# A change to a kernel

A Trainium2 kernel in raw Bass. Each change is traced through the code before it is run; then its result is given, and at the end why.

## The inputs

From the reference program:

~~~python
kernel_name = 'mk_macaron_d1_jaxref_r8_1a96ea'
~~~

The reference program's inputs, by name, type and shape:

~~~text
L0_attn_x: float32 [2, 1024, 128]
L0_attn_W_dkv: float32 [128, 32]
L0_attn_W_uk: float32 [32, 512]
L0_attn_W_uv: float32 [32, 512]
L0_attn_W_dq: float32 [128, 64]
L0_attn_W_uq: float32 [64, 512]
L0_attn_W_qr: float32 [64, 256]
L0_attn_W_kr: float32 [128, 32]
L0_attn_W_out: float32 [512, 128]
L0_attn_idx_wq: float32 [128, 256]
L0_attn_idx_wk: float32 [128, 64]
L0_attn_idx_w: float32 [4]
L0_attn_raw_delta: float32 [16]
L0_ffn_w_qkv: float32 [128, 384]
L0_ffn_w_o: float32 [128, 128]
L0_ffn_g1: float32 [128]
L0_ffn_b1: float32 [128]
L0_ffn_wg: float32 [128, 8]
L0_ffn_w1: float32 [8, 128, 512]
L0_ffn_bb1: float32 [8, 512]
L0_ffn_w2: float32 [8, 512, 128]
L0_ffn_bb2: float32 [8, 128]
L0_ffn_g2: float32 [128]
L0_ffn_b2: float32 [128]
~~~

## The kernel

This version passes the check below. Parts that the changes do not touch are left out, as marked.

~~~python
from contextlib import ExitStack
import numpy as np
import concourse.bass as bass
from concourse import mybir
F32 = mybir.dt.float32
BF16 = mybir.dt.bfloat16
F32R = mybir.dt.float32r
U32 = mybir.dt.uint32
F16 = mybir.dt.float16
ALU = mybir.AluOpType
ACT = mybir.ActivationFunctionType
AX_X = mybir.AxisListType.X
P = 128
B, L, D = 2, 1024, 128
TOK = B * L
NT = TOK // P
TB = L // P
BANK = 512
NG = TOK // BANK
H, HD = 16, 8
PAIRS = B * H // 2
E, F = 8, 512
FC = F // P
FFN_EPS = 1e-5
NEG = -1.0e30
PARTS = 2
STRIP = 32
VW = HD + 1
TILE = 64
PRODS = PARTS * PARTS * HD
MAXROWS = 3
ROWS = PRODS + MAXROWS
RING = 4
NH, DH, DC, DCQ, DR = 8, 64, 32, 64, 32
NIH = 4
LW, KTS = 64, 96
NSEL = KTS - LW
HALF = DR // 2
BT = 16
NB = B * L // BT
GB = BT // 4
PHASES = B * TB // 2
PER = NB // PHASES
GR = 6
OHR = 8
SHIFT = 4
AHEAD = 5
OHPARTS = 3
ROWKV = 2 * DR + DC
ROWG = ROWKV + DC
SCALE2 = float((DH + DR) ** -0.5)
def far_tile(q):
    return q // 4 * TB + 4 + q % 4
def near_tile(q):
    return q // 4 * TB + 3 - q % 4
def place(i):
    q, r = divmod(i, PER)
    far = (r // 2) % 2 == 0
    return q, far, (far_tile if far else near_tile)(q), 2 * (r // 4) + r % 2
def position(d):
    q, k = divmod(d, 8)
    return q * PER + 4 * (k // 2) + k % 2
def chunks(tile, k):
    tt = tile % TB
    return tt + (1 if k >= 4 or tt == 0 else 0)
def onehots():
    units = []
    for i in range(NB):
        q, far, tile, k = place(i)
        if not far:
            units += [(i, c) for c in range(chunks(tile, k))]
    return units
def tile_of(s):
    return (near_tile if s % 2 else far_tile)(s // 2)
def scores_of(s):
    return tile_of(s) % TB * P + LW
def index_units():
    units = []
    for q in range(PHASES):
        base = PER * (q - 1) - SHIFT
        for half in range(2):
            units += [(base - 5 + 2 * half + h // 2, 2 * q, half, h) for h in range(NIH)]
        units += [(base + 4 + h // 2, 2 * q + 1, 0, h) for h in range(NIH)]
        units += [(base + 7, 2 * q, None, None)]
    return sorted(units, key=lambda u: u[0])
def select_steps():
    steps = []
    for q in range(PHASES):
        base = PER * (q - 1) - SHIFT
        steps += [(base - 3, 2 * q, "add0"), (base - 1, 2 * q, "add1")]
        steps += [(base + x // 2, 2 * q, x) for x in range(11)] + [(base + 6, 2 * q, "out")]
        steps += [(base + 6, 2 * q + 1, "add0")]
        steps += [(base + 7 + x // 2, 2 * q + 1, x) for x in range(11)] + [(base + 13, 2 * q + 1, "out")]
    return sorted(steps, key=lambda u: u[0])
ONEHOTS = onehots()
OH_AT = {i: [n for n, u in enumerate(ONEHOTS) if u[0] == i] for i in range(NB)}
INDEX = index_units()
IX_AT = {u[1:]: v for v, u in enumerate(INDEX)}
SCORED = [v for v, u in enumerate(INDEX) if u[2] is not None]
STEPS = select_steps()
QORDER = [1, 3, 4, 6, 0, 2, 5, 7]
QPLACE = [QORDER.index(t) for t in range(TB)]
MSLOTS = 5
# ... lines 104 to 107 left out
UNITS = len(PASS1)
GROUPS = [(0, 1), (2, 3), (4, 5), (6, 7), (8,)]
GROUP_OF = [g for u in range(UNITS) for g, us in enumerate(GROUPS) if u in us]
EARLY = 4
HALFWAY = 5
S_RING = 3
PT_RING = 6
TOTAL = UNITS * PAIRS
def first_block(g, kc):
    return [t >= kc for t in QORDER[4 * g:4 * g + 4]].index(True)
def places(u):
    at, out = 0, []
    for g, kc in PASS2[u]:
        p = first_block(g, kc)
        out.append((g, kc, p, at))
        at += 4 - p
    assert at == 4
    return out
def diagonals(u):
    return [at for g, kc, p, at in places(u) if QORDER[4 * g + p] == kc]
CUT = [u for u in range(UNITS) if diagonals(u)]
VSIZE = (2 * TB - 1) * VW + STRIP
ROW_LOADS = 16 * (2 * 3 + 1)
ARENA = 36992 * 4
def constants():
    f = np.float32
    q, k = np.arange(P)[:, None], np.arange(P)[None, :]
    sel = LW + np.arange(NSEL)[None, :]
    override = sel > q
    sign = np.where(np.arange(P) % DR < HALF, -1.0, 1.0)[:, None]
    c = {"ident": np.eye(P),
         "mask_qk": np.where(k > q, NEG, 0.0),
         "iota8": np.broadcast_to(np.arange(E), (P, E)),
         "nonlocal": np.where(k <= q, 3e38, -3e38),
         "keep": np.where(override, 0.0, 1.0),
         "fill": np.where(override, np.broadcast_to(sel, (P, NSEL)), 0.0),
         "key": np.arange(P)[:, None] + P * np.arange(4)[None, :],
         "swap": np.eye(P)[np.arange(P) ^ HALF],
         "sign": sign}
    return {n: np.ascontiguousarray(v.astype(f)) for n, v in c.items()}
def block_masks():
    g, h, t = (a.reshape(-1, 1) for a in np.meshgrid(np.arange(BT // 4), np.arange(NH), np.arange(4), indexing="ij"))
    k, tok = np.arange(P)[None, :], 4 * g + t
    own = np.where(k // NSEL == t, 0.0, -NEG)
    valid = [(k >= 16 * r + tok + 1) & (k <= 16 * r + tok + LW) for r in range(4)] + [np.broadcast_to(k >= LW, (P, P))]
    return np.ascontiguousarray(np.concatenate([np.concatenate([np.where(v, 0.0, -NEG), own], 1) for v in valid], 1).astype(np.float32))
def rotations():
    theta = (1.0 / np.float32(10000.0) ** (np.float32(2.0) * np.arange(HALF, dtype=np.float32) / np.float32(DR))).astype(np.float32)
    th = np.tile(theta.astype(np.float64), P // HALF)[:, None]
    t = np.arange(L)
    sign = np.where(np.arange(P) % DR < HALF, -1.0, 1.0)[:, None]
    tabs = []
    for pos in (t, np.where(t < LW, t, 2 * t - (LW - 1))):
        a = pos[None, :] * th
        tabs += [np.cos(a), sign * np.sin(a)]
    return np.ascontiguousarray(np.stack(tabs, 1).astype(np.float32))
def const_layout():
    at, off = {}, 0
    for n, v in constants().items():
        at[n] = (off, v.shape[1])
        off += v.shape[1]
    return at, off
def build(nc, ins, const_ap, rot_ap, mask_ap, out):
    at, width = const_layout()
    ffn = {n[7:]: a for n, a in ins.items() if n.startswith("L0_ffn_")}
    attn = {n[8:]: a for n, a in ins.items() if n.startswith("L0_attn_")}
    q_rows = nc.dram_tensor("q_rows", (PAIRS, 2, PARTS, HD, L), F32, kind="Internal").ap()
    k_rows = nc.dram_tensor("k_rows", (PAIRS, 2, HD, PARTS, L), F32, kind="Internal").ap()
    zero_rows = nc.dram_tensor("zero_rows", (MAXROWS, L), F32, kind="Internal").ap()
    wt_rows = nc.dram_tensor("wt_rows", (E, TOK), F32, kind="Internal").ap()
    kv_rows = nc.dram_tensor("kv_rows", (B * L, ROWG), F32, kind="Internal").ap()
    idx_rows = nc.dram_tensor("idx_rows", (PHASES, P * NSEL), F16, kind="Internal").ap()
    with ExitStack() as ctx:
        def sb(name, shape, dt=F32):
            return ctx.enter_context(nc.sbuf_tensor(name, shape, dt))
        def sem(name):
            return ctx.enter_context(nc.semaphore(name))
        twin = [ctx.enter_context(nc.psum_tensor(f"twin{i}", [P, 2 * BANK], F32)) for i in range(4)]
        bank = [twin[i // 2][:, i % 2 * BANK:(i % 2 + 1) * BANK] for i in range(8)]
        const = sb("const", [P, width])
        def cst(name):
            o, n = at[name]
            return const[:, o:o + n]
        ident = cst("ident")
        ident_b = sb("ident_b", [P, P], BF16)
        mask_qk = sb("mask_qk_b", [P, 4, P], BF16)
        X = sb("X", [P, NT, D])
        XN = sb("XN", [P, NT, D])
        XT = sb("XT", [P, TOK])
        ATT = sb("ATT", [P, NT, D])
        ACC = ATT[:, :, :].rearrange("p t d -> p (t d)")
        HN = sb("HN", [P, NT, D])
        stats = sb("stats", [P, NT, 6])
        mv = sb("mv", [P, NT, 2])
        vareps = sb("vareps", [P, NT])
        rstd = sb("rstd", [P, NT])
        neghalf = sb("neghalf", [P, NT])
        w_qkv = sb("w_qkv", [P, 3 * D])
        w_o = sb("w_o", [P, D])
        wg = sb("wg", [P, E])
        gains = sb("gains", [P, 4, D])
# ... lines 209 to 212 left out
        WKV = sb("WKV", [P, 2 * DR + DC])
        WIQ = sb("WIQ", [P, NIH * DH])
        WIK = sb("WIK", [P, 2 * DH])
        WDQ = sb("WDQ", [P, DCQ])
        WQR = sb("WQR", [DCQ, NH * DR])
        AQ = sb("AQ", [DCQ, NH * DC])
        MO = sb("MO", [P, NH * DC // P, D])
        idx_w = sb("idx_w", [P, NIH])
        delta_col = sb("delta_col", [P, 6])
        RT = sb("RT", [P, NSEL])
# ... lines 223 to 232 left out
        IDX = sb("IDX", [P, PHASES, P // 4], U32)
        arena_at = -(-nc.sbuf_base // 32) * 32
        arena = sb("arena", [P, ARENA // 4])
        views = {}
        def view(part, shape, dt=F32, rows=P):
            n = int(np.prod(shape)) * (2 if dt == BF16 else 4) // 4
            off = views.get(part, 0)
# ... lines 240 to 255 left out
        XR = [view("experts", (TOK,), F32R) for part in range(2)]
        W1R = [[view("experts", (F,), F32R) for part in range(2)] for i in range(2)]
        W2R = [[view("experts", (FC, D), F32R) for part in range(2)] for i in range(2)]
        WT = view("experts", (TOK,), rows=E)
        WB = [view("experts", (TOK,)) for i in range(2)]
        YW = [view("experts", (BANK,)) for i in range(2)]
        VA = view("ffn", (PAIRS, 2, TB, VW))
        QB = [view("ffn", (L,), F32R) for i in range(RING)]
        KB = [view("ffn", (L,), F32R) for i in range(RING)]
        VS = [view("ffn", (VSIZE,)) for i in range(RING)]
        OT = view("ffn", (BANK,))
        PT = [view("ffn", (2, BANK)) for i in range(PT_RING)]
# ... lines 268 to 270 left out
        MB = view("ffn", (P,), BF16)
        MT = view("ffn", (P,))
# ... lines 273 to 276 left out
        QALL = view("sel", (NH, TOK))
        OA = QALL[0:DC]
        RAW = QALL.rearrange("p h t -> p (h t)")
        ROT = QALL[:, NH // 2:, L:]
        CQ = QALL[0:DCQ, NH // 2:NH // 2 + 2, 0:L]
        KL = view("sel", (B, LW + L))
        KVS = view("sel", (NT, ROWG))
        KV64 = view("sel", (NT, DC))
        views["sel2"] = views["tab"] = views["sel"]
        QT = [view("sel", (L,)) for i in range(2)]
        TAB = [view("tab", (8, P), BF16) for part in range(OHPARTS)]
        views["oax"] = views["sel"]
        QI = view("sel", (2, TOK))
        OAX = view("oax", (NH * DC // P, TOK))
        KI = view("sel", (TOK,))
        RLS = view("sel", (4, BANK))
        RL = [RLS[:, i, :] for i in range(4)]
        MASKF = RLS.rearrange("p a n -> p (a n)")[:, 0:5 * 2 * P]
        SC = [view("sel", (L,)) for i in range(2)]
        T1 = SC[0]
        WOUT = SC[1][:, 0:4 * D].rearrange("p (j d) -> p j d", d=D)
        UQT = SC[1][:, 4 * D:6 * D].rearrange("p (j d) -> p j d", d=DCQ)
        UKT = SC[1][:, 6 * D:7 * D].rearrange("p (j d) -> p j d", d=DC)
        UVT = SC[1][:, 7 * D:8 * D].rearrange("p (j d) -> p j d", d=DC)
        G = [view("sel", (GB, ROWG)) for i in range(GR)]
# ... lines 302 to 304 left out
        MU, QRD, QRL = ([t[:, i * L:(i + 1) * L] for i in range(2)] for t in (ATTf, HNf, XNf))
        OH = [XNf.bitcast(BF16)[:, i * BANK:(i + 1) * BANK] for i in range(OHR)]
        REST = XNf[:, 0:8 * P].rearrange("p (t n) -> p t n", n=P)
        GTS = [HNf[:, i * BANK:(i + 1) * BANK] for i in range(3)]
        PTS = [ATTf[:, i * 3 * P:(i + 1) * 3 * P] for i in range(2)]
        PB = [ATTf[:, 6 * P + i * 2 * P:6 * P + (i + 1) * 2 * P] for i in range(3)]
        QS = [ATTf[:, 3 * BANK + i * 2 * P:3 * BANK + (i + 1) * 2 * P] for i in range(2)]
        IDXB = XT[:, :].bitcast(F16)
# ... lines 313 to 322 left out
        setup_done, filled, masks_ready = sem("setup_done"), sem("filled"), sem("masks_ready")
# ... lines 324 to 331 left out
        s1_done, max_done, top_ready, mb_ready, mt_done, mt_ready, maxrow_loaded = (sem(n) for n in ("s1_done", "max_done", "top_ready", "mb_ready", "mt_done", "mt_ready", "maxrow_loaded"))
# ... lines 333 to 381 left out
        def sp_maxrows(sp, c, it, buf):
            sp.wait_ge(mt_ready, PAIRS * c + it + 1)
            for s in range(2):
                r, j = TILE * s + PRODS, s * MAXROWS * TB
                sp.dma_start(QB[buf][r:r + MAXROWS, :].bitcast(F32).rearrange("r (t q) -> r t q", q=P),
                             MT[j:j + MAXROWS * TB, :]).then_inc(maxrow_loaded, 16)
        def sp_spill(sp, c, b):
            sp.wait_ge(low_done, 8 * c + 8 // B * (b + 1))
            pairs, t = slice(b * (PAIRS // B), (b + 1) * (PAIRS // B)), slice(b * L, (b + 1) * L)
            for r in range(PARTS):
                sp.dma_start(q_rows[pairs, :, r].rearrange("j s d t -> (j s) d t"), qparts[:, r, t].bitcast(F32)).then_inc(rows_spilled[b], 16)
            sp.dma_start(k_rows[pairs].rearrange("j s d r t -> (j s d) r t"), kparts[:, :, t].bitcast(F32)).then_inc(rows_spilled[b], 16)
        def sp_expert(sp, c, e, buf):
            if not isinstance(e, int):
                sp.wait_ge(split_done, E * c + e - 1)
            w1e = w1_d[e] if isinstance(e, int) else w1_d[bass.ds(e, 1)].rearrange("a d f -> (a d) f")
            w2e = w2_d[e] if isinstance(e, int) else w2_d[bass.ds(e, 1)].rearrange("a p c d -> p (a c) d")
            sp.dma_start(W1[buf], w1e).then_inc(ew_loaded[buf], 16)
            sp.dma_start(W2[buf], w2e).then_inc(ew_loaded[buf], 16)
        def sp_weights(sp, c, e, buf):
            if not isinstance(e, int):
                sp.wait_ge(acc_done, ACC0 + NG * E * c + NG * (e - 1))
            row = wt_rows[e:e + 1] if isinstance(e, int) else wt_rows[bass.ds(e, 1)]
            sp.dma_start(WB[buf], row.rearrange("a t -> (a t)").partition_broadcast(P)).then_inc(wb_loaded[buf], 16)
        def sp_ffn(sp, c):
# ... lines 407 to 410 left out
            if c == 0:
                sp.wait_ge(zeroed, 1)
                sp.dma_start(zero_rows, PT[0][0:MAXROWS, :, :].rearrange("p s n -> p (s n)")).then_inc(zero_stored, 16)
            sp_spill(sp, c, 0)
            sp.wait_ge(zero_stored, 16)
# ... lines 416 to 438 left out
        def sp_sel_loads(sp):
            sp.wait_ge(w_loaded, 16 * 10)
            for dst, src in ((WKV[:, 0:DR], attn["W_kr"]), (WKV[:, DR:DR + HALF], attn["W_kr"][:, HALF:]),
                             (WKV[:, DR + HALF:2 * DR], attn["W_kr"][:, 0:HALF]), (WKV[:, 2 * DR:], attn["W_dkv"]),
                             (WIQ[:, :], attn["idx_wq"]), (WIK[:, 0:DH], attn["idx_wk"]), (WIK[:, DH:], attn["idx_wk"]),
                             (WDQ[:, :], attn["W_dq"]), (WQR[:, :], attn["W_qr"]),
                             (idx_w[:, :], attn["idx_w"].partition_broadcast(P))):
                sp.dma_start(dst, src).then_inc(sel_w_loaded, 16)
            for x in range(P // HALF):
                sp.dma_start(delta_col[x * HALF:(x + 1) * HALF, 0:1], attn["raw_delta"].rearrange("(i a) -> i a", a=1)).then_inc(delta_loaded, 16)
            sp.dma_start(bb1[:, :, :], ffn["bb1"].rearrange("e (f p) -> p e f", p=P), allow_slow_non_contiguous=True).then_inc(bb1_loaded, 16)
        def sp_near(sp, q):
            sp.wait_ge(near_ready, q + 1)
            sp.dma_start(idx_rows[q:q + 1].rearrange("a (p k) -> p (a k)", k=NSEL), bidh[:, q % 2, :]).then_inc(idx_stored, 16)
            sp.wait_ge(idx_stored, 16 * (q + 1))
            if q == 0:
                sp.wait_ge(cq_ready, 4)
            for half in range(2):
                if q:
                    sp.wait_ge(oh_ready, len([i for i, c in ONEHOTS if i < q * PER - PER // 2 * (1 - half)]))
                k = slice(half * 4 * BANK, (half + 1) * 4 * BANK)
                sp.dma_start(IDXB[:, k], idx_rows[q][k].partition_broadcast(P)).then_inc(idxb_loaded[half], 16)
        def sp_moved(sp, q):
            sp.wait_ge(oa_ready, 4 * (q + 1))
            for tile in (far_tile(q), near_tile(q)):
                t = slice(tile * P, (tile + 1) * P)
                for h in range(NH):
                    sp.dma_start(OAX[h % 4 * DC:(h % 4 + 1) * DC, h // 4, t], OA[:, h, t]).then_inc(oa_moved[q // 4], 16)
# ... lines 467 to 506 left out
        def pool_rstd(pool, n):
            for k in range(2):
                h = slice(k * NT // 2, (k + 1) * NT // 2)
                pool.wait_ge(var_ready, 2 * n + k + 1)
                pool.tensor_tensor(rstd[:, h], vareps[:, h], neghalf[:, h], ALU.pow).then_inc(rstd_ready, 1)
# ... lines 512 to 524 left out
        def pool_fill(pool, c):
            pool.memset(VA[:, :, :, :, HD:VW], 1.0)
            if c == 0:
                pool.memset(PT[0][0:MAXROWS, :, :], 0.0).then_inc(zeroed, 1)
            pool.wait_ge(xn_ready, NG * (2 * c + 1))
            pool.memset(MB.bitcast(F32), 0.0)
# ... lines 531 to 539 left out
        def pool_maxrows(pool, c, it):
# ... lines 541 to 546 left out
            if not isinstance(turned_before, int) or turned_before:
                pool.wait_ge(mt_done, turned_before)
            pool.tensor_scalar(parts[0], rowmax[:, :, :], -1.0, None, ALU.mult)
            pool.tensor_scalar(maxrest[:, :, :], rowmax[:, :, :], -1.0, None, ALU.mult)
# ... lines 551 to 569 left out
        def pool_step(pool, c, b, it, buf, left, visit):
            for u in range(HALFWAY, UNITS):
                pool_cut(pool, c, it, buf, u)
            if left >= 1:
                for u in range(HALFWAY):
                    pool_cut(pool, c, it + 1, (buf + 1) % RING, u)
            if left >= 2:
                pool_maxrows(pool, c, it + 2)
# ... lines 578 to 605 left out
        def pe_turn(pe, tile, n, ready, base):
            for g in range(NG):
                pe.wait_ge(ready, base + g + 1)
                for t in range(4):
                    m = pe.transpose(bank[g][:, t * P:(t + 1) * P], tile(4 * g + t), ident)
                m.then_inc(turned, 1)
        def pe_pass1(pe, c, it, buf, u, visit, slot):
            n = PAIRS * c + it
            if u == 0:
                pe.wait_ge(rows_loaded[buf], ROW_LOADS * (PAIRS // RING * c + visit + 1))
            at = 0
            for j, (qt, k0, blocks) in enumerate(PASS1[u]):
                for s in range(2):
                    r = slice(TILE * s, TILE * (s + 1))
                    q = QPLACE[qt]
                    m = pe.matmul(bank[2 * slot + s][:, at * P:(at + blocks) * P], QB[buf][r, q * P:(q + 1) * P],
                                  KB[buf][r, k0 * P:(k0 + blocks) * P], start=(j == 0), stop=True, skip_group_check=True)
                at += blocks
            if PASS1[u][0][0] == PASS1[u][0][1]:
                for s in range(2):
                    m = pe.matmul(bank[2 * slot + s][:, :], ident_b[:, :], mask_qk[:, :, :].rearrange("p a q -> p (a q)"),
                                  start=False, stop=True, skip_group_check=True)
            m.then_inc(s1_done, 1)
        def pe_maxrows(pe, c, it):
            n = PAIRS * c + it
            pe.wait_ge(att_done, ATT0 + n - 1)
            pe.wait_ge(mb_ready, n + 1)
            pe.transpose(bank[7][:, :].bitcast(BF16)[:, 0:P], MB, ident_b[:, :]).then_inc(mt_done, 1)
        def pe_scores(pe, c, it, buf, u, left):
            n = PAIRS * c + it
            m = UNITS * it + u
            if u == 0:
                pe.wait_ge(maxrow_loaded, 32 * n + 32)
            if left >= 2:
                pe.wait_ge(max_done, MAX0 + TOTAL * c + m + UNITS + EARLY - 1)
            else:
                pe.wait_ge(max_done, MAX0 + TOTAL * c + min(m + UNITS + EARLY - 1, TOTAL))
                pe.wait_ge(exp_done, EXP0 + TOTAL * c + m - S_RING + 1)
            slot = 2 * u % S_RING
            for j, (g, kc, p, at) in enumerate(places(u)):
                for s in range(2):
                    r = slice(TILE * s, TILE * (s + 1))
                    x = pe.matmul(bank[2 * slot + s][:, at * P:(at + 4 - p) * P], KB[buf][r, kc * P:(kc + 1) * P],
                                  QB[buf][r, (4 * g + p) * P:(4 * g + 4) * P], start=(j == 0), stop=True, skip_group_check=True)
            x.then_inc(st_done, 1)
        def pe_next(pe, c, it, buf, m, u, visit):
            pe.wait_ge(exp_done, EXP0 + TOTAL * c + m)
            pe_pass1(pe, c, it, buf, u, visit, (2 * ((u + HALFWAY) % UNITS) + 1) % S_RING)
        def pe_values(pe, c, it, buf, group):
# ... lines 655 to 658 left out
                pe.wait_ge(exp_done, EXP0 + UNITS * n + GROUPS[group][-1] + 1)
            pe.wait_ge(cut_done, len(CUT) * n + len([u for u in CUT if u <= GROUPS[group][-1]]))
            for u in GROUPS[group]:
                for g, kc, p, at in places(u):
                    for s in range(2):
                        r = (2 * s + g) * STRIP
                        v = (s * TB + kc) * VW
                        m = pe.matmul(bank[6][r:r + STRIP, p * P:], VS[buf][:, v:v + STRIP],
                                      PT[(UNITS * buf + u) % PT_RING][:, s, at * P:(at + 4 - p) * P], start=(kc == 0), stop=True,
                                      skip_group_check=True)
            m.then_inc(pv_done, 1)
        def pe_outputs(pe, c, it):
            pe.wait_ge(att_done, ATT0 + PAIRS * c + it)
            pe.wait_ge(ot_ready, OT0 + PAIRS * c + it + 1)
            for t in range(4):
                m = pe.transpose(bank[7][:, t * P:(t + 1) * P], OT[:, t * P:(t + 1) * P], ident)
            m.then_inc(o_turned, 1)
        def pe_step(pe, c, b, it, buf, left, visit):
            two, one = (buf + 2) % RING, (buf + 1) % RING
            for u in range(HALFWAY, UNITS):
                pe_scores(pe, c, it, buf, u, left)
                if left >= 2:
                    pe_next(pe, c, it + 2, two, UNITS * it + u, u - HALFWAY, visit + (buf + 2) // RING)
                if u == HALFWAY:
                    pe_values(pe, c, it, buf, 1)
                if u == HALFWAY + 1 and left >= 1:
                    pe_maxrows(pe, c, it + 1)
                if u == HALFWAY + 2:
                    pe_values(pe, c, it, buf, 2)
                if u == HALFWAY + 3:
                    pe_values(pe, c, it, buf, 3)
            if left == 0:
                pe_values(pe, c, it, buf, 4)
                pe_outputs(pe, c, it)
                return
            for u in range(HALFWAY):
                pe_scores(pe, c, it + 1, one, u, left)
                if left >= 2:
                    pe_next(pe, c, it + 2, two, UNITS * (it + 1) + u, u + EARLY, visit + (buf + 2) // RING)
                if u == 0:
                    pe_values(pe, c, it, buf, 4)
                if u == 2:
                    pe_outputs(pe, c, it)
                if u == 4:
                    pe_values(pe, c, it + 1, one, 0)
        def pe_ffn(pe, c):
# ... lines 705 to 720 left out
            for g in range(NG):
# ... lines 722 to 724 left out
                m.then_inc(v_done, 1)
            pe.wait_ge(masks_ready, 1)
            pe.wait_ge(va_ready, NG * (c + 1))
            pe.wait_ge(low_done, 8 * (c + 1))
# ... lines 729 to 759 left out
            for gq in range(NG):
                pe.wait_ge(wt_ready, NG * c + gq + 1)
                pe.matmul(bank[4 + gq][:, :], bb2[:, :], WT[:, gq * BANK:(gq + 1) * BANK], start=True, stop=True).then_inc(b2_done, 1)
            pe.wait_ge(acc0_ready, NG * (c + 1))
            pe.wait_ge(xr2_ready, NG * (c + 1))
# ... lines 765 to 770 left out
        def run_experts(eng, expert, c):
            with eng.Fori(0, E // 2 - 1) as i:
                for k in range(2):
                    expert(eng, c, i * 2 + k, k, i, False)
            for k in range(2):
                expert(eng, c, E - 2 + k, k, E // 2 - 1, k == 1)
        def run_steps(eng, step, c):
            per = PAIRS // B // RING
            for b in range(B):
                n = per - (b == B - 1)
                with eng.Fori(0, n) as i:
                    for k in range(RING):
                        step(eng, c, b, i * RING + b * (PAIRS // B) + k, k, PAIRS, i + b * per)
            for k in range(RING):
                step(eng, c, B - 1, PAIRS - RING + k, k, RING - 1 - k, B * per - 1)
# ... lines 786 to 807 left out
        def pe_sel(pe):
# ... lines 809 to 829 left out
            for n in range(8):
                pe.matmul(bank[n][:, :], WIQ[:, (n % 2) * P:(n % 2 + 1) * P], XT[:, (n // 2) * BANK:(n // 2 + 1) * BANK],
                          start=True, stop=True).then_inc(qi_done, 1)
            for n in range(4):
                pe.wait_ge(qi_ready, n + 1)
                pe.matmul(bank[n][:, :], WIK[:, :], XT[:, n * BANK:(n + 1) * BANK], start=True, stop=True).then_inc(ki_done, 1)
            for q in range(4):
                pe.wait_ge(qi_ready, 5 + q)
# ... lines 838 to 845 left out
            for n in range(4):
                if n >= 2:
                    pe.wait_ge(kv_ready, n - 1)
                pe.matmul(bank[2 + n][0:ROWKV, :], WKV[:, :], XT[:, n * BANK:(n + 1) * BANK], start=True, stop=True).then_inc(kt_done, 1)
            for n in range(4):
                if n < 2:
                    pe.wait_ge(kv_ready, 3 + n)
                else:
                    pe.wait_ge(cq_ready, n - 1)
                pe.matmul(bank[6 + n % 2][0:DCQ, :], WDQ[:, :], XT[:, n * BANK:(n + 1) * BANK], start=True, stop=True).then_inc(cq_done, 1)
            pe_index(pe, INDEX[IX_AT[0, None, None]])
            pe.wait_ge(cq_ready, 4)
# ... lines 858 to 901 left out
        def pe_raw_queries(pe, n):
            g, b = n // B, n % B
            for half in range(2):
                blk = slice(half * BANK, (half + 1) * BANK)
                if n >= 1:
                    pe.wait_ge(qt_ready, 2 * (n - 1) + half + 1)
                pe.matmul(bank[2 + half][:, :], AQ[:, g * P:(g + 1) * P], CQ[:, b, blk], start=True, stop=True).then_inc(qt_done, 1)
                if n >= 1:
                    pe.wait_ge(mu_ready, 2 * (n - 1) + half + 1)
                pe.matmul(bank[6 + half][:, :], WQR[:, g * P:(g + 1) * P], CQ[:, b, blk], start=True, stop=True).then_inc(mu_done, 1)
        def pe_index(pe, unit):
            _, s, half, h = unit
# ... lines 914 to 917 left out
            if half is None:
                pe.wait_ge(far_ready, s // 2 + 1)
                pe.transpose(o[0:NSEL, 0:P], bidf[:, s // 2 % 2, :], ident).then_inc(ix_done, 1)
                return
            tile = tile_of(s)
# ... lines 923 to 925 left out
            pe.matmul(o[:, 0:hi - lo], QI[r, h // 2, tile * P:(tile + 1) * P], KI[r, b * L + lo:b * L + hi],
                      start=True, stop=True).then_inc(ix_done, 1)
        def pe_keys(pe, x):
            q, far, tile, k = place(x)
# ... lines 930 to 945 left out
        def pe_scored(pe, x):
# ... lines 947 to 958 left out
            v = 4 if tile % TB == 0 and k < 4 else k % 4
            pe.matmul(o[:, 0:2 * P], ident_b[:, :], maskb[:, v, :], start=False, stop=True, skip_group_check=True).then_inc(s_done, 1)
        def pe_turned(pe, x):
            q, far, tile, k = place(x)
            pe.wait_ge(pn_ready, x + 1)
            if x >= 1:
                pe.wait_ge(pts_ready, x)
            for part in range(2):
                m = pe.transpose(bank[6][:, part * P:(part + 1) * P], PB[x % 3][:, part * P:(part + 1) * P], ident)
            if not far:
                for g in range(GB):
                    m = pe.transpose(bank[6][:, 2 * P + g * DC:2 * P + (g + 1) * DC],
                                     GTS[x % 3][2 * DR:ROWKV, g * P:(g + 1) * P], ident[2 * DR:ROWKV, 2 * DR:ROWKV])
            m.then_inc(tp_done, 1)
# ... lines 973 to 986 left out
        def act_turn(act, n, gain=None, bias=None):
            for g in range(NG):
                act.wait_ge(turned, NG * n + g + 1)
                dst = XT[:, g * BANK:(g + 1) * BANK]
                if gain is None:
                    m = act.activation(dst, bank[g][:, :], ACT.Copy)
                else:
                    m = act.activation(dst, bank[g][:, :], ACT.Identity, scale=gain, bias=bias)
                m.then_inc(xt_ready, 1)
        def act_exp(act, c, it, buf, u):
            n = PAIRS * c + it
            act.wait_ge(st_done, UNITS * n + u + 1)
            old = u - PT_RING
            act.wait_ge(pv_done, PV0 + len(GROUPS) * (n if old >= 0 else n - 1) + GROUP_OF[old % UNITS] + 1)
            act.activation(PT[(UNITS * buf + u) % PT_RING].rearrange("p s n -> p (s n)"), twin[2 * u % S_RING][:, :], ACT.Exp,
                           scale=float(HD) ** -0.5).then_inc(exp_done, 1)
        def act_maxrow(act, c, it):
            n = PAIRS * c + it
            act.wait_ge(mt_done, n + 1)
            if not isinstance(n, int) or n:
                act.wait_ge(maxrow_loaded, 32 * n)
            act.activation(MT[0:2 * MAXROWS * TB, :], bank[7][:, :].bitcast(BF16)[0:2 * MAXROWS * TB, 0:P], ACT.Copy).then_inc(mt_ready, 1)
        def act_step(act, c, b, it, buf, left, visit):
            n = PAIRS * c + it
            one = (buf + 1) % RING
            for u in range(HALFWAY, UNITS):
                act_exp(act, c, it, buf, u)
                if left >= 1 and u == HALFWAY + 1:
                    act_maxrow(act, c, it + 1)
            if left >= 1:
                for u in range(2):
                    act_exp(act, c, it + 1, one, u)
            act.wait_ge(pv_done, PV0 + len(GROUPS) * (n + 1))
            act.wait_ge(o_turned, OTURN0 + n)
            act.activation(OT[:, :], bank[6][:, :], ACT.Copy).then_inc(ot_ready, 1)
            if left >= 1:
                for u in range(2, HALFWAY):
                    act_exp(act, c, it + 1, one, u)
        def act_ffn(act, c):
            n_turn = (0, 4)[c]
            act_turn(act, n_turn)
            for n in range(8):
                act.wait_ge(qk_done, 8 * c + n + 1)
                b, k = n // 4, n % 4
                t = b * L + k % 2 * BANK
                act.activation((qparts, kparts)[k // 2][:, 0, t:t + BANK], bank[4 + k][:, :], ACT.Copy).then_inc(high_done, 1)
            for g in range(NG):
                act.wait_ge(v_done, NG * c + g + 1)
# ... lines 1035 to 1052 left out
            for gq in range(NG):
                act.wait_ge(w8_turned, NG * c + gq + 1)
                act.activation(WT[:, gq * BANK:(gq + 1) * BANK], bank[gq][0:E, :], ACT.Copy).then_inc(wt_ready, 1)
            for gq in range(NG):
                act.wait_ge(b2_done, NG * c + gq + 1)
                act.activation(ACC[:, gq * BANK:(gq + 1) * BANK], bank[4 + gq][:, :], ACT.Copy).then_inc(acc0_ready, 1)
            run_experts(act, act_expert, c)
        def act_expert(act, c, e, buf, visit, last):
            act.activation(bias1[buf][:, :], bb1[:, :, :].rearrange("p e f -> p (e f)")[:, bass.ds(e * FC, FC)], ACT.Copy)
            act.drain()
            for tb in range(NG):
                u = E * NG * c + e * NG + tb
                act.wait_ge(y_done, Y0 + u - 1)
                for f in range(FC):
                    act.wait_ge(a_done, u * FC + f + 1)
                    act.activation(H1[tb % 2][:, f, :], bank[f][:, :], ACT.Gelu_apprx_tanh, bias=bias1[buf][:, f:f + 1])
                    act.activation(H1R[tb % 2][0][:, f, :], bank[f][:, :], ACT.Gelu_apprx_tanh,
                                   bias=bias1[buf][:, f:f + 1]).then_inc(gelu_done, 1)
        def act_log(act, tensors):
            act.drain()
            for t in tensors:
                act.activation(t, t, ACT.Exp, scale=-1.0)
            act.drain()
            for t in tensors:
                m = act.activation(t, t, ACT.Ln, bias=1.0)
            return m
        def act_sel(act):
            act.wait_ge(delta_loaded, 16 * 8)
            act.activation(delta_col[:, 1:2], delta_col[:, 0:1], ACT.Exp, scale=-1.0).then_inc(sig_ready, 1)
            act.wait_ge(uqk_turned, 1)
            act.activation(UQT.rearrange("p a b -> p (a b)"), bank[4][:, 0:NH // 2 * DCQ], ACT.Copy).then_inc(uqk_ready, 1)
            act.activation(UKT.rearrange("p a b -> p (a b)"), bank[5][:, 0:NH // 2 * DC], ACT.Copy).then_inc(uqk_ready, 1)
            act.activation(UVT.rearrange("p a b -> p (a b)"), bank[5][:, NH // 2 * DC:NH * DC], ACT.Copy).then_inc(uqk_ready, 1)
            act.wait_ge(prep_done, 1)
            for k in range(2):
                act.activation(AQ[:, :].rearrange("p (j s c) -> p s j c", s=2, c=DC)[:, k],
                               bank[6 + k][0:DCQ, 0:NH // 2 * DC].rearrange("p (j c) -> p j c", c=DC), ACT.Copy).then_inc(prep_ready, 1)
            act.activation(MO[:, :, :].rearrange("p a d -> p (a d)"), bank[4][:, 0:NH * DC // P * D], ACT.Copy).then_inc(prep_ready, 1)
            act.wait_ge(ang_ready, 1)
            act.activation(delta_col[:, 3:5], delta_col[:, 1:3], ACT.Sin).then_inc(trig_ready, 1)
            act_turn(act, 3)
            for n in range(8):
                act.wait_ge(qi_done, n + 1)
                act.activation(QI[:, n % 2, (n // 2) * BANK:(n // 2 + 1) * BANK], bank[n][:, :], ACT.Copy).then_inc(qi_ready, 1)
            for q in range(4):
                act.wait_ge(kv_done, q + 1)
# ... lines 1099 to 1106 left out
            for n in range(4):
                act.wait_ge(kt_done, n + 1)
                act.activation(ATTf[0:2 * DR, n * BANK:(n + 1) * BANK], bank[2 + n][0:2 * DR, :], ACT.Abs)
                b, t = n // 2, (n % 2) * BANK
                act.activation(KL[2 * DR:ROWKV, b, LW + t:LW + t + BANK], bank[2 + n][2 * DR:ROWKV, :], ACT.Copy).then_inc(kt_c, 1)
            act_log(act, (ATTf[0:2 * DR, :],)).then_inc(kt_log, 1)
            for n in range(4):
                act.wait_ge(cq_done, n + 1)
                act.activation(CQ[:, n // 2, (n % 2) * BANK:(n % 2 + 1) * BANK], bank[6 + n % 2][0:DCQ, :], ACT.Copy).then_inc(cq_ready, 1)
            act_index(act, INDEX[IX_AT[0, None, None]])
            for n in range(2 * B):
# ... lines 1118 to 1149 left out
        def act_index(act, unit):
# ... lines 1151 to 1154 left out
            if half is None:
                q = s // 2
                src = o[0:NSEL, 0:P].rearrange("p (g t) -> p t g", t=4)
                for t in range(4):
                    m = act.activation(IDX[t * NSEL:(t + 1) * NSEL, q, :], src[:, t, :], ACT.Copy)
                    m.then_inc(ix_out if t == 3 else idx_ready, 1)
                return
            n = min(scores_of(s), (half + 1) * BANK) - half * BANK
# ... lines 1163 to 1170 left out
        def act_queries(act, j):
            _, _, tile, k = place(2 * j)
            t0 = tile * P + k * BT
            if j >= 2:
                act.wait_ge(s_done, 2 * j - 2)
            act.activation(QS[j % 2].rearrange("p (g h t) -> p g h t", h=NH, t=4),
                           QALL[:, :, t0:t0 + 2 * BT].rearrange("p h (g t) -> p g h t", t=4), ACT.Copy).then_inc(qs_ready, 1)
        def act_turned(act, x):
            far = place(x)[1]
            act.wait_ge(tp_done, x + 1)
            if x >= 2:
                act.wait_ge(ob_done, x - 1)
            n = 2 * P if far else 3 * P
            act.activation(PTS[x % 2][:, 0:n], bank[6][:, 0:n], ACT.Copy).then_inc(pts_ready, 1)
        def act_weights(act, x):
            act.wait_ge(min_ready, x + 1)
            if x >= 3:
                act.wait_ge(tp_done, x - 2)
            act.activation(PB[x % 3], bank[2 + x % 2][:, 0:2 * P], ACT.Exp, scale=-1.0, bias=col[:, x % 3:x % 3 + 1],
                           accum_out=total[:, x % 3:x % 3 + 1]).then_inc(pb_ready, 1)
        def act_scaled(act, x):
            act.wait_ge(inverse_ready, x + 1)
            act.activation(PB[x % 3], PB[x % 3], ACT.Identity, scale=inverse[:, x % 3:x % 3 + 1]).then_inc(pn_ready, 1)
        def dve_norm(dve, src, dst, n, done):
            for k, h in enumerate(dve_sums(dve, src)):
                dve.wait_ge(rstd_ready, 2 * n + k + 1)
                for t in h:
                    m = dve.tensor_scalar(dst[:, t, :], src[:, t, :], mv[:, t, 0:1], rstd[:, t:t + 1], ALU.subtract, ALU.mult)
                    if done is not None and t % 4 == 3:
                        m.then_inc(done, 1)
        def dve_sums(dve, src):
            halves = [range(h * NT // 2, (h + 1) * NT // 2) for h in range(2)]
            for h in halves:
                for t in h:
                    dve.bn_stats(stats[:, t, :], src[:, t, :])
                dve.drain()
                for t in h:
                    dve.bn_aggr(mv[:, t, :], stats[:, t, :])
                dve.drain()
                dve.tensor_scalar(vareps[:, h[0]:h[-1] + 1], mv[:, h[0]:h[-1] + 1, 1], FFN_EPS, None, ALU.add).then_inc(var_ready, 1)
            return halves
        def dve_max(dve, c, it, u):
# ... lines 1213 to 1230 left out
        def dve_maxrows(dve, c, it):
            n = PAIRS * c + it
            dve.drain()
            if not isinstance(n, int) or n:
                dve.wait_ge(mb_ready, n)
            dve.tensor_reduce(rowmax[:, :, :].rearrange("p s t -> p (s t)"), partial[:, :, :, :].rearrange("p s t j -> p (s t) j"),
                              AX_X, ALU.max).then_inc(top_ready, 1)
            dve.drain()
        def dve_outputs(dve, c, b, it):
            dve.wait_ge(o_turned, OTURN0 + PAIRS * c + it + 1)
            o = bank[7][:, :].rearrange("p (t s h d) -> p s h t d", t=4, s=2, h=2)
            for s in range(2):
                dve.reciprocal(rsum[:, s, :, :], o[:, s, :, :, HD])
            dve.drain()
            att = ATT[:, :, :].rearrange("p t d -> p (t d)")[:, b * L:(b + 1) * L].rearrange("p (h t d) -> p h t d", h=2, d=D)
            for s in range(2):
                m = dve.tensor_tensor(att[:, :, :, bass.ds((it - b * TB) * (2 * HD) + s * HD, HD)], o[:, s, :, :, 0:HD],
                                      rsum[:, s, :, :].unsqueeze(3).broadcast_to([P, 2, 4, HD]), ALU.mult)
            m.then_inc(att_done, 1)
        def dve_step(dve, c, b, it, buf, left, visit):
            if left >= 2:
                for u in range(UNITS):
                    dve_max(dve, c, it + 2, u)
                dve_maxrows(dve, c, it + 2)
            dve_outputs(dve, c, b, it)
        def dve_split(dve, c, e, buf, visit):
            dve.wait_ge(ew_loaded[buf], 32 * (E // 2 * c + 1 + visit))
            for w, parts in ((W1[buf], W1R[buf]), (W2[buf], W2R[buf])):
                dve.tensor_scalar(parts[0][...], w, 1.0, None, ALU.mult)
            dve.drain()
            for w, parts in ((W1[buf], W1R[buf]), (W2[buf], W2R[buf])):
                m = dve.tensor_tensor(parts[1][...], w, parts[0][...].bitcast(F32), ALU.subtract)
            m.then_inc(split_done, 1)
        def dve_expert(dve, c, e, buf, visit, last):
            for tb in range(NG + 1):
# ... lines 1266 to 1271 left out
                if tb >= 1:
                    t, k = slice((tb - 1) * BANK, tb * BANK), (tb - 1) % 2
                    if tb == 1:
                        dve.wait_ge(wb_loaded[buf], 16 * (E // 2 * c + 1 + visit))
                    dve.wait_ge(y_done, Y0 + u)
                    dve.tensor_tensor(YW[k], bank[4 + k][:, :], WB[buf][:, t], ALU.mult).then_inc(acc_done, 1)
                    dve.drain()
                    m = dve.tensor_tensor(ACC[:, t], ACC[:, t], YW[k], ALU.add)
                    if last and tb == NG:
                        m.then_inc(sum_ready, 1)
                    if tb == 2 and not last:
                        dve_split(dve, c, e + 1, 1 - buf, visit + buf)
        def dve_ffn(dve, c):
            ln = (0, 4)[c]
            dve_norm(dve, X, XN, ln, xn_ready)
            if c == 0:
                dve.wait_ge(const_loaded, 16)
                dve.tensor_copy(ident_b[:, :], ident)
                dve.tensor_copy(mask_qk[:, :, :], cst("mask_qk").unsqueeze(1).broadcast_to([P, 4, P])).then_inc(masks_ready, 1)
            for n in range(8):
                b, k = n // 4, n % 4
                t = slice(b * L + k % 2 * BANK, b * L + (k % 2 + 1) * BANK)
                p = (qparts, kparts)[k // 2]
                dve.wait_ge(high_done, 8 * c + n + 1)
                dve.tensor_tensor(p[:, 1, t], bank[4 + k][:, :], p[:, 0, t].bitcast(F32), ALU.subtract).then_inc(low_done, 1)
            dve.memset(partial[:, :, :, :], -3.0e38)
            dve.drain()
            dve.wait_ge(filled, RING * c + 1)
            for it in range(2):
                for u in range(UNITS):
                    dve_max(dve, c, it, u)
                dve_maxrows(dve, c, it)
            run_steps(dve, dve_step, c)
            dve_split(dve, c, 0, 0, 0)
# ... lines 1306 to 1324 left out
            def per_tile(k):
                return g16[:, k, :].unsqueeze(2).broadcast_to([P, NT, E])
# ... lines 1327 to 1379 left out
        def dve_sel(dve):
# ... lines 1381 to 1442 left out
            for n in range(2 * B):
                halves = [slice(half * BANK, (half + 1) * BANK) for half in range(2)]
                dve.wait_ge(mu_log, n + 1)
                for half in range(2):
                    m = MU[n % 2][:, halves[half]]
                    dve.scalar_tensor_tensor(m, bank[6 + half][:, :], 0.0, m, ALU.max, ALU.add).then_inc(mu_ready, 1)
                dve.drain()
                if n >= 2:
                    dve.wait_ge(q_placed[n % 2], 16 * 16 * (n // 2))
                for k, dst in ((0, QRD[n % 2]), (1, QRL[n % 2])):
# ... lines 1453 to 1457 left out
                    dve.drain()
                    dve.tensor_tensor(dst, dst, T1, ALU.add).then_inc(qr_ready, 1)
                    dve.drain()
            for u in STEPS:
# ... lines 1462 to 1507 left out
        def dve_select(dve, unit):
# ... lines 1509 to 1511 left out
            if step in ("add0", "add1"):
# ... lines 1513 to 1515 left out
                for h in range(1, NIH):
# ... lines 1517 to 1520 left out
                    dve.scalar_tensor_tensor(o, RL[(r - 1) % 4][:, 0:n] if h == 1 else o,
                                             sgp[:, h - 1:h] if h < NIH - 1 else sg[:, h - 1:h], RL[r % 4][:, 0:n],
                                             ALU.mult, ALU.add).then_inc(sc_used, 2 if h == 1 else 1)
                return
            if step == "out":
                f = bidf[:, q % 2, :]
                if s % 2 == 0:
# ... lines 1528 to 1530 left out
                    dve.drain()
                    dve.tensor_scalar(f, f, float(tile // TB * L), None, ALU.add).then_inc(far_ready, 1)
                    return
                fh = bidh[:, q % 2, :]
                if q >= 2:
                    dve.wait_ge(idx_stored, 16 * (q - 1))
                if tile % TB == 0:
# ... lines 1538 to 1540 left out
                    dve.drain()
                    dve.tensor_tensor(fh, near0[:, :], cst("fill"), ALU.add).then_inc(near_ready, 1)
                else:
                    dve.tensor_copy(fh, bidx[:, :]).then_inc(near_ready, 1)
# ... lines 1545 to 1556 left out
        def dve_onehot(dve, x):
            q, far, tile, k = place(x)
            if far:
                return
            dve.wait_ge(idxb_loaded[k // 4], 16 * (q + 1))
            for c, n in enumerate(OH_AT[x]):
                if n >= OHR:
                    dve.wait_ge(gt_done, ONEHOTS[n - OHR][0] + 1)
                dve.tensor_scalar(OH[n % OHR], IDXB[:, k * BANK:(k + 1) * BANK], cst("key")[:, c:c + 1], None, ALU.is_equal)\
                   .then_inc(oh_ready, 1)
        def dve_keys(dve, x):
            dve.wait_ge(gt_done, x + 1)
            if x >= 3:
                dve.wait_ge(tp_done, x - 2)
            dve.tensor_tensor(GTS[x % 3][0:ROWKV].rearrange("p (t j) -> p t j", j=NSEL),
                              bank[4 + x % 2][0:ROWKV, :].rearrange("p (t j) -> p t j", j=NSEL),
                              RT[0:ROWKV, :].unsqueeze(1).broadcast_to([ROWKV, BT, NSEL]), ALU.mult).then_inc(gts_ready, 1)
        def dve_least(dve, x):
            dve.wait_ge(s_done, x + 1)
            if x >= 3:
                dve.wait_ge(pb_ready, x - 2)
            dve.tensor_reduce(col[:, x % 3:x % 3 + 1], bank[2 + x % 2][:, 0:2 * P], AX_X, ALU.min).then_inc(min_ready, 1)
        def dve_inverse(dve, x):
            dve.wait_ge(pb_ready, x + 1)
            dve.reciprocal(inverse[:, x % 3:x % 3 + 1], total[:, x % 3:x % 3 + 1]).then_inc(inverse_ready, 1)
        def dve_attended(dve, j):
            dve.wait_ge(ob_done, 4 * j + 4)
            o = bank[7][j % 4 * DC:(j % 4 + 1) * DC, :]
            for pair in range(2):
                _, _, tile, k = place(4 * j + 2 * pair)
                t0 = tile * P + k * BT
                cols = slice(pair * 2 * P, (pair + 1) * 2 * P)
                m = dve.tensor_copy(OA[:, :, t0:t0 + 2 * BT].rearrange("p h (g t) -> p g h t", t=4),
                                    o[:, cols].rearrange("p (g h t) -> p g h t", h=NH, t=4))
            m.then_inc(oa_ready, 1)
        @block.sync
        def _(sp):
            sp.dma_start(X[:, :, :], attn["x"].rearrange("b (t p) d -> p (b t) d", p=P)).then_inc(x_loaded, 16)
            sp_expert(sp, 0, 0, 0)
            sp_expert(sp, 0, 1, 1)
            sp_sel_loads(sp)
            sp_ffn(sp, 0)
            sp_sel(sp)
            sp_ffn(sp, 1)
            sp.wait_ge(x_ready, 3)
            sp.dma_start(out.rearrange("b (t p) d -> p (b t) d", p=P), X[:, :, :]).then_inc(stored, 16)
            sp.wait_ge(stored, 16)
        @block.gpsimd
        def _(pool):
            pool.memset(neghalf[:, :], -0.5)
            pool.memset(spare[:, 0:1], 0.0).then_inc(setup_done, 1)
            pool.drain()
            pool_ffn(pool, 0)
            pool_sel(pool)
            pool_ffn(pool, 1)
        @block.tensor
        def _(pe):
            pe.wait_ge(const_loaded, 16)
            pe.wait_ge(w_loaded, 16 * 10)
            pe_ffn(pe, 0)
            pe_sel(pe)
            pe_ffn(pe, 1)
        @block.scalar
        def _(act):
# ... lines 1621 to 1627 left out
            act.wait_ge(setup_done, 1)
            act.activation(spare[:, 1:2], spare[:, 0:1], ACT.Copy).then_inc(exp_done, EXP0)
            act.activation(spare[:, 2:3], spare[:, 0:1], ACT.Copy).then_inc(gelu_done, GELU0)
            act_ffn(act, 0)
            act_sel(act)
            act_ffn(act, 1)
        @block.vector
        def _(dve):
            dve.memset(spare[:, 4:5], 0.0).then_inc(pv_done, PV0)
            dve.memset(spare[:, 5:6], 0.0).then_inc(o_turned, OTURN0)
            dve.memset(spare[:, 18:19], 0.0).then_inc(ot_ready, OT0)
            dve.memset(spare[:, 6:7], 0.0).then_inc(att_done, ATT0)
            dve.memset(spare[:, 7:8], 0.0).then_inc(y_done, Y0)
            dve.memset(spare[:, 8:9], 0.0).then_inc(acc_done, ACC0)
            dve.memset(spare[:, 9:10], 0.0).then_inc(max_done, MAX0)
            dve.wait_ge(x_loaded, 16)
            dve_ffn(dve, 0)
            dve_sel(dve)
            dve_ffn(dve, 1)
_INS = ["L0_attn_x", "L0_attn_W_dkv", "L0_attn_W_uk", "L0_attn_W_uv", "L0_attn_W_dq", "L0_attn_W_uq", "L0_attn_W_qr",
# ... lines 1648 to 1650 left out
def kernel(**inputs):
# ... lines 1652 to 1655 left out
    for name in _INS:
        a = np.ascontiguousarray(inputs[name])
        arrays[f"in_{name}"] = a
        aps[name] = nc.dram_tensor(f"in_{name}", a.shape, mybir.dt.from_np(a.dtype), kind="ExternalInput").ap()
    table = np.ascontiguousarray(np.concatenate(list(constants().values()), axis=1))
    arrays["in_constants"] = table
    const_ap = nc.dram_tensor("in_constants", table.shape, F32, kind="ExternalInput").ap()
    out = nc.dram_tensor("out_x", (B, L, D), F32, kind="ExternalOutput").ap()
    turns = rotations()
    arrays["in_rotations"] = turns
    rot_ap = nc.dram_tensor("in_rotations", turns.shape, F32, kind="ExternalInput").ap()
    masks = block_masks()
    arrays["in_masks"] = masks
    mask_ap = nc.dram_tensor("in_masks", masks.shape, F32, kind="ExternalInput").ap()
# ... lines 1670 to 1673 left out
~~~

## The check

Each version is built for the chip and then run in the instruction-level simulator with its race detector on. The run must end, and the outputs must be finite and agree with the reference within bounds. A version can fail by a data race, a semaphore race, a deadlock, NaN or inf, wrong values, a read of memory that it has not written, or a refusal by the build. The simulator fills memory that was never written with NaN and refuses most reads of bytes that still belong to an earlier tile. The race detector takes semaphore waits and drains, with what follows from them, as order. Queue order serves between TensorE's matmuls and transposes, except in the row-tile case below; on another engine it does not order a compute instruction's write after an earlier compute instruction's read, whatever the distance. It also counts as data races, when nothing orders them, two engines on one PSUM bank and 32-partition quadrant, reads included; two matmuls from different row tiles of one tiling mode into one bank and quadrant; and two Pool instructions in which different Q7 cores both read or both write the same 16 partitions, the cores being counted from each operand's start partition. A wait on an engine's compute instruction covers its earlier compute instructions. Most reads of SBUF or PSUM bytes last written under another tensor's name are refused, padding included.

## Change 1, to the kernel above

~~~diff
--- before.py
+++ after.py
@@ -622,15 +622,20 @@
                                   KB[buf][r, k0 * P:(k0 + blocks) * P], start=(j == 0), stop=True, skip_group_check=True)
                 at += blocks
             if PASS1[u][0][0] == PASS1[u][0][1]:
-                for s in range(2):
-                    m = pe.matmul(bank[2 * slot + s][:, :], ident_b[:, :], mask_qk[:, :, :].rearrange("p a q -> p (a q)"),
-                                  start=False, stop=True, skip_group_check=True)
+                for h in range(2):
+                    for r in range(2):
+                        rows = slice(TILE * r, TILE * (r + 1))
+                        m = pe.matmul(bank[2 * slot + (r + h) % 2][:, :], ident_b[rows, :], mask_qk[rows, :, :].rearrange("p a q -> p (a q)"),
+                                      start=False, stop=True, skip_group_check=True)
             m.then_inc(s1_done, 1)
         def pe_maxrows(pe, c, it):
             n = PAIRS * c + it
             pe.wait_ge(att_done, ATT0 + n - 1)
             pe.wait_ge(mb_ready, n + 1)
-            pe.transpose(bank[7][:, :].bitcast(BF16)[:, 0:P], MB, ident_b[:, :]).then_inc(mt_done, 1)
+            for r in range(2):
+                rows = slice(TILE * r, TILE * (r + 1))
+                m = pe.matmul(bank[7][:, rows], MB[rows, :], ident_b[rows, rows], start=True, stop=True)
+            m.then_inc(mt_done, 1)
         def pe_scores(pe, c, it, buf, u, left):
             n = PAIRS * c + it
             m = UNITS * it + u
@@ -671,7 +676,13 @@
             pe.wait_ge(att_done, ATT0 + PAIRS * c + it)
             pe.wait_ge(ot_ready, OT0 + PAIRS * c + it + 1)
             for t in range(4):
-                m = pe.transpose(bank[7][:, t * P:(t + 1) * P], OT[:, t * P:(t + 1) * P], ident)
+                for r in range(2):
+                    rows = slice(TILE * r, TILE * (r + 1))
+                    o, x = bank[7][:, t * P + TILE * r:t * P + TILE * (r + 1)], OT[rows, t * P:(t + 1) * P]
+                    if t == 0:
+                        m = pe.matmul(o, x, ident[rows, rows], start=True, stop=True)
+                    else:
+                        m = pe.transpose(o, x, ident[rows, rows])
             m.then_inc(o_turned, 1)
         def pe_step(pe, c, b, it, buf, left, visit):
             two, one = (buf + 2) % RING, (buf + 1) % RING
@@ -1005,7 +1016,7 @@
             act.wait_ge(mt_done, n + 1)
             if not isinstance(n, int) or n:
                 act.wait_ge(maxrow_loaded, 32 * n)
-            act.activation(MT[0:2 * MAXROWS * TB, :], bank[7][:, :].bitcast(BF16)[0:2 * MAXROWS * TB, 0:P], ACT.Copy).then_inc(mt_ready, 1)
+            act.activation(MT[0:2 * MAXROWS * TB, :], bank[7][0:2 * MAXROWS * TB, 0:P], ACT.Copy).then_inc(mt_ready, 1)
         def act_step(act, c, b, it, buf, left, visit):
             n = PAIRS * c + it
             one = (buf + 1) % RING
~~~

### Trace

1. The diff, hunk by hunk.
- Hunk 1, `pe_pass1`: two 128-row mask matmuls become four 64-row ones; `rows` 0:64 or 64:128 of `ident_b` and `mask_qk`, output `bank[2 * slot + (r + h) % 2]`, `start=False`; `s1_done` on the last.
- Hunk 1, `pe_maxrows`: the bf16 transpose of `MB` becomes two matmuls, `MB[rows, :]` by `ident_b[rows, rows]`, fp32 into `bank[7][:, rows]`, `start=True`; `mt_done` on the second.
- Hunk 2, `pe_outputs`: each 128×128 transpose of `OT` becomes two 64-row instructions into `bank[7]`, matmuls at t = 0, transposes at t = 1..3; `o_turned` on the last.
- Hunk 3, `act_maxrow`: reads `bank[7][0:48, 0:128]` as fp32 instead of the bf16 view.

2. Which tile does a 64-row instruction use? The Trainium skill, "TensorE: Matmul & The Clock Gate", states that the row tile comes from the partition where `lhsT` and `rhs` start in SBUF, and that matmuls in distinct row groups run concurrently, starting about 4 ns apart. So r = 0 (partitions 0–63) is row tile 0 and r = 1 (64–127) is row tile 64. Each new output covers 128 partitions, all four quadrants. The Trainium skill, "PSUM — Partial Sum Buffer", warns that different row tiles may not access one bank at the same time, that software must synchronise them, and that such writes raise the collision error. The check withdraws queue order between TensorE instructions from different row tiles of one tiling mode that write one bank and quadrant.

3. Mask values in `pe_pass1`. The loop for slot 0:
- (h0, r0): bank 0, rows 0:64
- (h0, r1): bank 1, rows 64:128
- (h1, r0): bank 1, rows 0:64
- (h1, r1): bank 0, rows 64:128

`ident_b[0:64, :].T @ mask_qk[0:64]` gives mask rows 0–63 on output partitions 0–63 and zeros below; r = 1 gives rows 64–127. Each bank receives both halves with `start=False`, over columns whose bits the score matmuls set. The sum equals the old single matmul. Both operands start on the same partition and both are bf16. The values hold.

4. Mask ordering in `pe_pass1`. The score matmuls just before use `r = slice(TILE * s, TILE * (s + 1))` into `bank[2 * slot + s]`: bank 0 only from row tile 0, bank 1 only from row tile 64. The old mask matmul used all 128 rows, a different tiling mode. Now (h0, r0) and (h0, r1) keep the same pairing as the scores. Then (h1, r0) writes bank 1, columns 0:512, from row tile 0, directly behind (h0, r1), which writes the same bank, the same columns and all four quadrants from row tile 64. Is anything between them? The loop holds no `wait_ge`, no drain and no `then_inc`; `m.then_inc(s1_done, 1)` comes after all four. Likewise (h1, r1) writes bank 0 from row tile 64 with nothing ordering it after (h0, r0) from row tile 0. Both are 64-row by 128-column tiles, one tiling mode. This is the unordered pair the detector counts. The branch runs when `PASS1[u][0][0] == PASS1[u][0][1]`; `PASS1` is defined in lines left out, so which u takes it is not printed.

5. `pe_maxrows`, independent of `PASS1`. Waits: `att_done` and `mb_ready`, both before the loop. r = 0: `lhsT` `MB[0:64, :]`, shape [64, 128], rhs [64, 64], output `bank[7][:, 0:64]`, 128 partitions. r = 1: `MB[64:128, :]`, output `bank[7][:, 64:128]`. Result: `out[m, n] = MB[n, m]`, the transpose, exact in fp32 from bf16. The second `start=True` clears bits, not data, and nothing accumulates afterwards, so columns 0:64 keep their values. Ordering: the two matmuls are adjacent, row tiles 0 and 64, one bank, quadrants 0–3, disjoint columns. The PSUM page's rule is by bank and quadrant, not by address, so disjoint columns do not separate them. No wait lies between them. In `pe_step` it is called at `u == HALFWAY + 1` (u = 6) whenever `left >= 1`; in the first `Fori` trip `left` is `PAIRS` = 16, it = 0, so it runs with it + 1 = 1, n = 1, on every schedule. A second certain race.

6. `act_maxrow`. `2 * MAXROWS * TB` = 2·3·8 = 48 partitions, columns 0:128 fp32, both halves written in step 5. `act.wait_ge(mt_done, n + 1)` is met by the increment on the r = 1 matmul; `mt_done` still rises once per call, so n = 1 waits for 2 as before. Whether that increment covers the r = 0 matmul: the check says a wait on an engine's compute instruction covers its earlier compute instructions, so the read is ordered. The footprint grows from 256 to 512 bytes per partition within bank 7; the `att_done` wait in `pe_maxrows` is unchanged and orders the whole of `dve_outputs`' read. `MT` is fp32 and receives the same numbers.

7. `pe_outputs`. Columns of `bank[7]`: t = 0: 0:64, 64:128; t = 1: 128:192, 192:256; t = 3: 384:448, 448:512. All 512 columns on 128 partitions are written, as `dve_outputs` reads them. At t = 0, `OT[rows, 0:128].T @ ident[rows, rows]` is the transpose half; fp32 operands in SBUF, output in PSUM. At t ≥ 1, `x` is [64, 128], the identity [64, 64], the output [128, 64] fp32; the printed `pe_turned` has a transpose of this partial form, though that alone does not prove the build accepts it. `ot_ready` and `att_done` waits stand, `o_turned` still rises once per `it`. Ordering: eight instructions alternate row tiles 0, 64, 0, 64 into bank 7 with no wait. The t = 0 pair are plain matmuls, so the rule applies to them outright. A third race, first at u == 2 of the second loop for it = 0.

8. Counts and space. No semaphore gains or loses an increment, no wait is removed, no buffer is added; a deadlock or a semaphore race has no source in the diff. The prologue calls to `pe_pass1` and `pe_maxrows` in `pe_ffn` are left out, as is the rest of the zeroing in `pool_fill`.

9. Weighing. Values are right in all hunks, and the operand shapes and start partitions obey the tile-position rule, so a build refusal is only a small possibility. Three places issue matmuls from row tiles 0 and 64 of one tiling mode into one bank and quadrant with only queue order between them. The mask pair on bank `2 * slot + 1` is likely met first, in the first pass-1 unit whose branch is taken; the `bank[7]` pair in `pe_maxrows` is certain from the printed lines in the first step of c = 0. The run should stop on a data race, a PSUM bank conflict between row tiles.

Verdict before the run: it fails with a data race (chance of passing: 4 in 100).

### Result

The version failed with a data race.

~~~text
PsumBankConflict: PSUM bank conflict (core 0): PE WRITE(twin1) and the earlier PE WRITE(twin1) both use PSUM bank 3, partitions 0-31, and nothing orders them: the earlier instruction is PE instruction #74 and engine PE is only synchronized with PE instructions through #56. PSUM collision: two Tensor Engine matmuls from different row tiles (stationary operands at SBUF partitions 64 and 0, tiling mode 64x128) write the same PSUM bank quadrant (partitions 0-127 and 0-127) without ordering. The PE array runs different row tiles of one tiling mode concurrently; on trn2 this is NRT error 1004 (PSUM_COLLISION) at 4 or more fp32 columns per matmul and silently wrong sums at 1-2 columns.
Prior Instruction I-2844 :  PE Matmult out=[dt.float32@twin1_set+512:[[1024, 128], [1, 512]]] in=[dt.bfloat16@mask_qk_b_set+32768:[[512, 64], [1, 512]], dt.bfloat16@ident_b_set+8192:[[128, 64], [1, 128]]] start_tensor_calc=False stop_tensor_calc=True tile_size=(64, 128) tile_position=(64, 0) 
Current Instruction I-2845 :  PE Matmult out=[dt.float32@twin1_set+512:[[1024, 128], [1, 512]]] in=[dt.bfloat16@mask_qk_b_set:[[512, 64], [1, 512]], dt.bfloat16@ident_b_set:[[128, 64], [1, 128]]] start_tensor_calc=False stop_tensor_calc=True tile_size=(64, 128) tile_position=(0, 0) 
~~~

## Trying a fix

Step 4 found this fault. Prior I-2844 is (h0, r1), stationary partitions 64–127; current I-2845 is (h1, r0), partitions 0–63. Both write `twin1` columns 512 up, bank 3, so slot 1; PE is synchronized only through #56, short of #74. Steps 5 and 7 found the bank 7 siblings.

~~~diff
--- before.py
+++ after.py
@@ -624,4 +624,6 @@
             if PASS1[u][0][0] == PASS1[u][0][1]:
                 for h in range(2):
+                    if h == 1:
+                        pe.drain()
                     for r in range(2):
                         rows = slice(TILE * r, TILE * (r + 1))
@@ -635,4 +637,6 @@
             for r in range(2):
                 rows = slice(TILE * r, TILE * (r + 1))
+                if r == 1:
+                    pe.drain()
                 m = pe.matmul(bank[7][:, rows], MB[rows, :], ident_b[rows, rows], start=True, stop=True)
             m.then_inc(mt_done, 1)
@@ -676,6 +680,8 @@
             pe.wait_ge(att_done, ATT0 + PAIRS * c + it)
             pe.wait_ge(ot_ready, OT0 + PAIRS * c + it + 1)
-            for t in range(4):
-                for r in range(2):
+            for r in range(2):
+                if r == 1:
+                    pe.drain()
+                for t in range(4):
                     rows = slice(TILE * r, TILE * (r + 1))
                     o, x = bank[7][:, t * P + TILE * r:t * P + TILE * (r + 1)], OT[rows, t * P:(t + 1) * P]
~~~

One drain separates the mask rounds, whose two matmuls use different banks, and one separates the halves in `pe_maxrows`. In `pe_outputs` the row half becomes the outer loop, so one drain suffices. Entry to each function is ordered by its waits or keeps the scores' pairing. Semaphore counts and space stay. The risks are how the build takes a PE drain, the partial transposes, and the fp32 matmul at t = 0 meeting padding in `OT`; a pass is likelier. Chance of passing: 80 in 100.

The patched version passed the check.

The pass confirms that a drain orders the two row tiles at all three places, and that the partial transposes build and give right values; it was not run on a chip. The patch cures the fault. No hunk was run alone, so the need for the two `bank[7]` drains is not proven. It gives up any overlap across each drain, and in `pe_outputs` the alternation of row tiles. After the second mask round each bank was last written from the other row tile, so the scores' pairing alone does not order the next use of that slot. That order rests on the waits, and partly on left-out lines: the body of `dve_max` and the first calls in `pe_ffn`. The pass shows that no race was reported there.

## Why change 1 failed

The Trainium skill, "PSUM — Partial Sum Buffer", gives the rule: different row tiles of one tiling mode must not write one bank and quadrant unordered. In the original kernel the mask matmul used all 128 rows, another tiling mode, and the score matmuls kept one row tile to each bank, so queue order sufficed.

A chip would be harmed: at 512 columns, both the page and the message give error 1004.

The trace in hindsight. Step 4 decided it. Its worked example used slot 0 (bank 1), and the message shows slot 1 (bank 3), which fits the same formula.

Step 4 rested on the left-out `PASS1`, and step 8 noted the left-out prologue in `pe_ffn`. The first result settles that the branch is taken and that this pair comes before the `bank[7]` pairs. The races of steps 5 and 7 were never reported by a run, since the patched version drains there too. Its pass settles step 7's doubt: the build accepts the 64-row transposes, and the values agree.

To carry over. When a 128-row matmul or transpose is split into 64-row halves, list the PSUM bank and the operand start partition of each half. One bank and quadrant written from both row tiles of one tiling mode needs, between the writes, a wait that covers the earlier write or a drain, even at disjoint columns.
